# Graph transformer layer: polynomial attention, edge aggregation and top-two expert routing

A Trainium2 kernel in Tile, and a series of changes to it. Each change is traced through the code, then its result is given.

The kernel processes 6250 nodes of 256 channels as 49 row tiles, with eight heads of 32, so `V1` is 33, `FW` is 577 and `NB` is 5. It sorts the edges into 128-slot chunks in `es_d`. A first node pass normalizes `x`, keeps the scaled queries in `hold` and accumulates quadratic key features against values in the PSUM tile `gram`, which is scaled by `coef` into `wmix`. A second pass, `mix`, applies `wmix` to the query features, while gathered neighbour rows are multiplied by a selection matrix on TensorE and added by VectorE into `acc` at an offset loaded from `boff`. Tokens are then sorted by expert, run through gathered expert weights and normalized; dependencies on tiles and slot releases, tracked by the framework, order the engines and DMAs.

## The inputs

The reference program's inputs, by name, type and shape:

~~~text
x: float32 [6250, 256]
src: int32 [100000]
dst: int32 [100000]
edge_weight: float32 [100000]
L0_mix_Wqkv: float32 [768, 256]
L0_mix_bqkv: float32 [768]
L0_mix_Wproj: float32 [256, 256]
L0_mix_bproj: float32 [256]
L0_mix_temperature: float32 [1, 8, 1, 1]
L0_ffn_gate_w: float32 [256, 16]
L0_ffn_gate_b: float32 [16]
L0_ffn_w1: float32 [16, 256, 512]
L0_ffn_b1: float32 [16, 512]
L0_ffn_w2: float32 [16, 512, 256]
L0_ffn_b2: float32 [16, 256]
L0_ffn_gamma: float32 [256]
L0_ffn_beta: float32 [256]
~~~

## The kernel

This version passes the check below.

~~~python
from contextlib import ExitStack
import concourse.bass as bass
import concourse.tile as tile
from concourse import mybir
from concourse.bass import ds
from concourse.masks import make_identity
from concourse._compat import with_exitstack
F32 = mybir.dt.float32
I32 = mybir.dt.int32
U32 = mybir.dt.uint32
AF = mybir.ActivationFunctionType
ALU = mybir.AluOpType
AX = mybir.AxisListType
PSUM = bass.MemoryType.PSUM
DRAM = bass.MemoryType.DRAM
DVE = mybir.EngineType.DVE
P = 128
LN_EPS = 1e-5
NORM_EPS = 1e-12
GRP = 4
def n_chunks(items, bins):
    return (items + bins * (P - 1)) // P
@with_exitstack
def gps_kernel(ctx: ExitStack, tc: tile.TileContext, x, src, dst, ew, wqkvT, bqkv, wprojT, bproj,
               temp, gate_w, gate_b, wpack, b2, gamma, beta, out):
    nc = tc.nc
    N, C = x.shape
    H = temp.shape[1]
    D = C // H
    NE = gate_w.shape[1]
    ROW = wpack.shape[1]
    KC = C // P
    FF = next(f for f in range(P, 8192, P) if KC * f + (f // P) * C + f // P == ROW)
    NF = FF // P
    EP, EC = src.shape
    NT = (N + P - 1) // P
    CHE = n_chunks(EP * EC, NT)
    CHM = n_chunks(2 * N, NE)
    SCALE = float(D) ** 0.25
    ND = D // 2 + 1
    NQ = ND * D
    FW = NQ + D + 1
    NB = (FW + P - 1) // P
    HH = H // 2
    V1 = D + 1
    HPB = 512 // (NB * V1)
    assert C == KC * P and NQ == (NB - 1) * P + D and FW <= NB * P
    def rows_of(t):
        return min(P, N - t * P)
    groups = [list(range(g, min(g + GRP, NT))) for g in range(0, NT, GRP)]
    def rows_dma(eng, dram, sb, g, store):
        full = [t for t in g if rows_of(t) == P]
        if full:
            d = dram[full[0] * P:(full[-1] + 1) * P, :].rearrange("(t p) c -> p t c", p=P)
            s = sb[:, :len(full), :]
            eng.dma_start(d, s) if store else eng.dma_start(s, d)
        for t in g:
            r = rows_of(t)
            if r < P:
                d, s = dram[t * P:t * P + r, :], sb[:r, t - g[0], :]
                eng.dma_start(d, s) if store else eng.dma_start(s, d)
    const = ctx.enter_context(tc.tile_pool(name="const", bufs=1))
    dram = ctx.enter_context(tc.tile_pool(name="dram", bufs=1, space=DRAM))
    big = ctx.enter_context(tc.tile_pool(name="big", bufs=1))
    xn_d = dram.tile([N, C], F32, name="xn_d")
    es_d = dram.tile([P * CHE, 4], I32, name="es_d")
    xs_d = dram.tile([P * CHM, C], F32, name="xs_d")
    ys_d = dram.tile([P * CHM, C], F32, name="ys_d")
    ident = const.tile([P, P], F32, name="ident")
    make_identity(nc, ident)
    ones = const.tile([P, P], F32, name="ones")
    nc.vector.memset(ones, 1.0)
    before = const.tile([P, P], F32, name="before")
    nc.gpsimd.affine_select(out=before, in_=ones, pattern=[[1, P]], base=0, channel_multiplier=-1,
                            compare_op=ALU.is_gt, fill=0.0)
    iota = const.tile([P, P], F32, name="iota")
    nc.gpsimd.iota(iota, pattern=[[1, P]], base=0, channel_multiplier=0,
                   allow_small_or_imprecise_dtypes=True)
    pidx = const.tile([P, 1], F32, name="pidx")
    nc.gpsimd.iota(pidx, pattern=[[0, 1]], base=0, channel_multiplier=1,
                   allow_small_or_imprecise_dtypes=True)
    zeros = const.tile([P, 512], F32, name="zeros")
    nc.vector.memset(zeros, 0.0)
    def sort_slots(pool, ps_pool, binf, np_, m, nb, nch, slot):
        jidx = pool.tile([P, nch], F32, name="jidx")
        nc.gpsimd.iota(jidx, pattern=[[1, nch]], base=0, channel_multiplier=0,
                       allow_small_or_imprecise_dtypes=True)
        none = pool.tile([P, m], F32, name="none")
        nc.vector.memset(none, 0.0)
        cnt = pool.tile([P, nb], F32, name="cnt")
        for b in range(nb):
            hot = pool.tile([P, m], I32, name="hot", bufs=2)
            nc.vector.tensor_scalar(hot[:np_], binf, float(b), None, op0=ALU.is_equal)
            nc.vector.tensor_reduce(cnt[:np_, b:b + 1], hot[:np_], AX.X, ALU.add)
        tot = ps_pool.tile([P, nb], F32, name="sort_ps")
        nc.tensor.matmul(tot, ones[:np_, :], cnt[:np_, :], start=True, stop=True)
        nci = pool.tile([P, nb], I32, name="nci")
        nc.vector.tensor_scalar(nci, tot, float(P - 1), None, op0=ALU.add)
        nc.vector.tensor_scalar(nci, nci, 7, None, op0=ALU.logical_shift_right)
        nchunk = pool.tile([P, nb], F32, name="nchunk")
        nc.vector.tensor_copy(nchunk, nci)
        cend = pool.tile([P, nb], F32, name="cend")
        nc.vector.tensor_tensor_scan(cend, nchunk, zeros[:, :nb], 0.0, op0=ALU.add, op1=ALU.add)
        base = pool.tile([P, nb], F32, name="base")
        nc.vector.tensor_sub(base, cend, nchunk)
        pre = ps_pool.tile([P, nb], F32, name="sort_ps")
        nc.tensor.matmul(pre[:np_], before[:np_, :np_], cnt[:np_, :], start=True, stop=True)
        nc.vector.scalar_tensor_tensor(base[:np_], base[:np_], float(P), pre[:np_], op0=ALU.mult,
                                       op1=ALU.add)
        nc.vector.tensor_scalar(base[:np_], base[:np_], -1.0, None, op0=ALU.add)
        nc.vector.memset(slot, 0.0)
        for b in range(nb):
            hot = pool.tile([P, m], I32, name="hot", bufs=2)
            nc.vector.tensor_scalar(hot[:np_], binf, float(b), None, op0=ALU.is_equal)
            seen = pool.tile([P, m], F32, name="seen", bufs=2)
            nc.vector.tensor_tensor_scan(seen[:np_], hot[:np_], none[:np_],
                                         base[:np_, b:b + 1], op0=ALU.add, op1=ALU.add)
            nc.vector.copy_predicated(slot, hot[:np_], seen[:np_])
        col = ps_pool.tile([P, 1], F32, name="sort_ps")
        nc.tensor.matmul(col[:nb], cend[0:1, :], ones[0:1, 0:1], start=True, stop=True)
        cendc = pool.tile([P, 1], F32, name="cendc")
        nc.vector.tensor_copy(cendc[:nb], col[:nb])
        past = pool.tile([P, nch], F32, name="past")
        nc.vector.tensor_scalar(past[:nb], jidx[:nb], cendc[:nb], None, op0=ALU.is_ge)
        for j in range(0, nch, 512):
            w = min(512, nch - j)
            ps = ps_pool.tile([P, 512], F32, name="sort_ps")
            nc.tensor.matmul(ps[:, :w], ones[:nb, :], past[:nb, j:j + w], start=True, stop=True)
            yield j, w, ps
    nodes = ctx.enter_context(ExitStack())
    edge = nodes.enter_context(tc.tile_pool(name="edge", bufs=1))
    boff = edge.tile([1, CHE], I32, name="boff")
    erow = edge.tile([P, EC], I32, name="erow")
    zed = edge.tile([P, CHE * 4], I32, name="sorted", tag="sorted")
    nc.gpsimd.memset(zed, 0)
    nc.sync.dma_start(es_d.rearrange("(p j) k -> p (j k)", p=P), zed)
    load = edge.tile([P, EC, 4], I32, name="load", tag="sorted")
    with tc.tile_pool(name="sort", bufs=1) as sp, tc.tile_pool(name="sort_p", bufs=2, space=PSUM) as spp:
        srci = sp.tile([P, EC], I32, name="srci")
        dsti = sp.tile([P, EC], I32, name="dsti")
        ewf = sp.tile([P, EC], F32, name="ewf")
        nc.sync.dma_start(srci[:EP], src)
        nc.sync.dma_start(dsti[:EP], dst)
        nc.sync.dma_start(ewf[:EP], ew)
        bini = sp.tile([P, EC], I32, name="bini")
        nc.vector.tensor_scalar(bini[:EP], srci[:EP], 7, None, op0=ALU.logical_shift_right)
        binf = sp.tile([P, EC], F32, name="binf")
        nc.vector.tensor_copy(binf[:EP], bini[:EP])
        nc.vector.tensor_scalar(bini[:EP], srci[:EP], P - 1, None, op0=ALU.bitwise_and)
        nc.vector.tensor_copy(load[:EP, :, 0], dsti[:EP])
        nc.vector.tensor_copy(load[:EP, :, 1].bitcast(F32), bini[:EP])
        nc.vector.tensor_copy(load[:EP, :, 2].bitcast(F32), ewf[:EP])
        nc.vector.memset(load[:EP, :, 3], 0)
        slot = sp.tile([P, EC], F32, name="slot")
        for j, w, ps in sort_slots(sp, spp, binf[:EP], EP, EC, NT, CHE, slot[:EP]):
            nc.vector.tensor_scalar(boff[:, j:j + w], ps[0:1, :w], float(NT - 1), float(C),
                                    op0=ALU.min, op1=ALU.mult)
        sloti = sp.tile([P, EC], I32, name="sloti")
        nc.vector.tensor_copy(sloti[:EP], slot[:EP])
        lane = sp.tile([P, EC], I32, name="lane")
        nc.vector.tensor_scalar(lane[:EP], sloti[:EP], P - 1, None, op0=ALU.bitwise_and)
        nc.vector.tensor_scalar(sloti[:EP], sloti[:EP], 7, None, op0=ALU.logical_shift_right)
        nc.vector.scalar_tensor_tensor(erow[:EP], lane[:EP], float(CHE), sloti[:EP], op0=ALU.mult,
                                       op1=ALU.add)
    scattered = []
    for c in range(EC):
        i = nc.gpsimd.indirect_dma_start(
            out=es_d, out_offset=bass.IndirectOffsetOnAxis(ap=erow[:EP, c:c + 1], axis=0),
            in_=load[:EP, c, :], in_offset=None)
        tc.declare_no_dep(i.ins, group="edges", reason="each edge has a slot of its own")
        tc.add_to_no_dep_group("edges", i.ins)
        scattered.append(i)
    wq = const.tile([P, KC, 3 * C], F32, name="wq")
    nc.sync.dma_start(wq, wqkvT.rearrange("(k p) f -> p k f", p=P))
    wp = const.tile([P, KC, C], F32, name="wp")
    nc.sync.dma_start(wp, wprojT.rearrange("(k p) f -> p k f", p=P))
    gw = const.tile([P, KC, NE], F32, name="gw")
    nc.sync.dma_start(gw, gate_w.rearrange("(k p) f -> p k f", p=P))
    b2s = const.tile([NE, C], F32, name="b2s")
    nc.sync.dma_start(b2s, b2)
    def row_bcast(v, n, name):
        t = const.tile([P, n], F32, name=name)
        nc.sync.dma_start(t, bass.AP(tensor=v.tensor, offset=v.offset, ap=[[0, P], [1, n]]))
        return t
    bq = row_bcast(bqkv, 3 * C, "bq")
    bp = row_bcast(bproj, C, "bp")
    gb = row_bcast(gate_b, NE, "gb")
    gam = row_bcast(gamma, C, "gam")
    bet = row_bcast(beta, C, "bet")
    fac = const.tile([P, 2, H], F32, name="fac")
    nc.sync.dma_start(fac[:, 0], bass.AP(tensor=temp.tensor, offset=temp.offset, ap=[[0, P], [1, H]]))
    nc.vector.tensor_scalar(fac[:, 0], fac[:, 0], SCALE * SCALE, None, op0=ALU.mult)
    nc.vector.memset(fac[:, 1], SCALE)
    coef = const.tile([P, NB], F32, name="coef")
    nc.vector.memset(coef, 1.0 / N)
    nc.vector.memset(coef[0:D, 0:1], 0.5 / N)
    nc.vector.memset(coef[0:D, NB - 1:NB], 0.5 / N)
    nc.vector.memset(coef[D:2 * D, NB - 1:NB], SCALE ** 2 / N)
    nc.vector.memset(coef[2 * D:2 * D + 1, NB - 1:NB], SCALE ** 4 / N)
    hold = big.tile([P, NT, C], F32, name="hold")
    acc = big.tile([P, NT, C], F32, name="acc")
    wmix = const.tile([P, H, NB, V1], F32, name="wmix")
    def inv_std(pool, var, w):
        s = pool.tile([P, GRP], F32, name="std", bufs=2)
        nc.vector.tensor_scalar(s[:, :w], var, LN_EPS, None, op0=ALU.add)
        nc.scalar.activation(s[:, :w], s[:, :w], AF.Sqrt)
        nc.vector.reciprocal(s[:, :w], s[:, :w])
        return s
    def stats(mv, i, src_ap, r, pool):
        st = pool.tile([P, 6], F32, name="bst", bufs=3)
        nc.vector.bn_stats(st[:r], src_ap)
        nc.vector.bn_aggr(mv[:r, i, :], st[:r])
    def transposed(pool, ps_pool, src_ap, r, name, ps_name):
        ps = ps_pool.tile([P, KC, P], F32, name=ps_name)
        for k in range(KC):
            nc.tensor.transpose(ps[:, k, :r], src_ap[:, k * P:(k + 1) * P], ident[:r, :r])
        t = pool.tile([P, KC, P], F32, name=name, bufs=2)
        nc.scalar.copy(t[:, :, :r], ps[:, :, :r])
        return t
    def features(pool, ext, h0, r):
        f = pool.tile([P, HH, FW], F32, name="feat", bufs=2)
        e = ext[:r, h0:h0 + HH, :]
        nc.vector.tensor_tensor(
            bass.AP(tensor=f.tensor, offset=f.offset,
                    ap=[[f.ap[0][0], r], [FW, HH], [D, ND], [1, D]]),
            bass.AP(tensor=e.tensor, offset=e.offset,
                    ap=[e.ap[0], [e.ap[1][0], HH], [0, ND], [1, D]]),
            bass.AP(tensor=e.tensor, offset=e.offset,
                    ap=[e.ap[0], [e.ap[1][0], HH], [1, ND], [1, D]]),
            op=ALU.mult)
        nc.scalar.copy(f[:r, :, NQ:NQ + D], e[:, :, 0:D])
        nc.scalar.copy(f[:r, :, NQ + D:FW], ones[:r, :HH].rearrange("p (h o) -> p h o", o=1))
        return f
    work = nodes.enter_context(tc.tile_pool(name="work", bufs=2))
    with tc.tile_pool(name="pa_g", bufs=1, space=PSUM) as pg, \
            tc.tile_pool(name="pa", bufs=1, space=PSUM) as pa:
        gram = pg.tile([P, (H + HPB - 1) // HPB, 512], F32, name="gram")
        for b in range(gram.shape[1]):
            nc.tensor.matmul(gram[:, b, :], ones, zeros[:, :512], start=True, stop=False,
                             skip_group_check=True)
        for g in groups:
            xg = work.tile([P, GRP, C], F32, name="xg", bufs=3)
            rows_dma(nc.sync, x, xg, g, False)
            mv = work.tile([P, GRP, 2], F32, name="mv", bufs=2)
            if rows_of(g[-1]) < P:
                nc.vector.memset(mv, 1.0)
            for i, t in enumerate(g):
                stats(mv, i, xg[:rows_of(t), i, :], rows_of(t), work)
            rstd = inv_std(work, mv[:, :len(g), 1], len(g))
            for i, t in enumerate(g):
                r = rows_of(t)
                nc.vector.tensor_scalar(xg[:r, i, :], xg[:r, i, :], mv[:r, i, 0:1],
                                        rstd[:r, i:i + 1], op0=ALU.subtract, op1=ALU.mult)
            rows_dma(nc.sync, xn_d, xg, g, True)
            for i, t in enumerate(g):
                r = rows_of(t)
                xT = transposed(work, pa, xg[:r, i, :], r, "xT", "tp")
                qkv = pa.tile([P, 2, 512], F32, name="qkv", bufs=2)
                for k in range(KC):
                    nc.tensor.matmul(qkv[:r, 0, :2 * C], xT[:, k, :r], wq[:, k, :2 * C],
                                     start=k == 0, stop=k == KC - 1)
                for k in range(KC):
                    nc.tensor.matmul(qkv[:r, 1, :C], xT[:, k, :r], wq[:, k, 2 * C:],
                                     start=k == 0, stop=k == KC - 1)
                qk = work.tile([P, 2 * H, D], F32, name="qk")
                nc.vector.tensor_add(qk[:r].rearrange("p h d -> p (h d)"), qkv[:r, 0, :2 * C],
                                     bq[:r, :2 * C])
                v1 = work.tile([P, H, V1], F32, name="v1")
                nc.scalar.copy(v1[:r, :, 0:1], ones[:r, :H].rearrange("p (h o) -> p h o", o=1))
                nc.vector.tensor_add(v1[:r, :, 1:V1],
                                     qkv[:r, 1, :C].rearrange("p (h d) -> p h d", d=D),
                                     bq[:r, 2 * C:].rearrange("p (h d) -> p h d", d=D))
                sq = work.tile([P, 2 * H, D], F32, name="sq")
                nc.scalar.activation(sq[:r], qk[:r], AF.Square)
                nrm = work.tile([P, 2 * H], F32, name="nrm")
                nc.vector.tensor_reduce(nrm[:r], sq[:r], AX.X, ALU.add)
                nc.scalar.activation(nrm[:r], nrm[:r], AF.Sqrt)
                nc.vector.tensor_scalar(nrm[:r, :H], nrm[:r, :H], SCALE, None, op0=ALU.mult)
                nc.vector.tensor_scalar(nrm[:r], nrm[:r], NORM_EPS, None, op0=ALU.max)
                nc.vector.reciprocal(nrm[:r], nrm[:r])
                nc.vector.tensor_mul(nrm[:r], nrm[:r], fac[:r].rearrange("p a h -> p (a h)"))
                nc.vector.tensor_mul(hold[:r, t, :].rearrange("p (h d) -> p h d", d=D), qk[:r, :H, :],
                                     nrm[:r, :H, None].to_broadcast([r, H, D]))
                ext = work.tile([P, H, D + D // 2], F32, name="ext")
                nc.vector.tensor_mul(ext[:r, :, :D], qk[:r, H:, :],
                                     nrm[:r, H:, None].to_broadcast([r, H, D]))
                nc.scalar.copy(ext[:r, :, D:], ext[:r, :, :D // 2])
                for h0 in range(0, H, HH):
                    f = features(work, ext, h0, r)
                    for h in range(h0, h0 + HH):
                        for b in range(NB):
                            w = min(P, FW - b * P)
                            o = ((h % HPB) * NB + b) * V1
                            nc.tensor.matmul(gram[:w, h // HPB, o:o + V1],
                                             f[:r, h - h0, b * P:b * P + w], v1[:r, h, :],
                                             start=False, stop=t == NT - 1, skip_group_check=True)
        for bank in range(gram.shape[1]):
            n = min(HPB, H - bank * HPB)
            gv = gram[:, bank, :n * NB * V1].rearrange("p (h b e) -> p h b e", b=NB, e=V1)
            for b in range(NB):
                w = min(P, FW - b * P)
                nc.vector.tensor_scalar(wmix[:w, bank * HPB:bank * HPB + n, b, :], gv[:w, :, b, :],
                                        coef[:w, b:b + 1], None, op0=ALU.mult)
    with tc.tile_pool(name="pb", bufs=2, space=PSUM) as pb, \
            tc.tile_pool(name="gnn", bufs=3) as gp, tc.tile_pool(name="pgnn", bufs=2, space=PSUM) as pgn:
        def mix(t, xg, i):
            r = rows_of(t)
            ext = work.tile([P, H, D + D // 2], F32, name="ext")
            q = hold[:r, t, :].rearrange("p (h d) -> p h d", d=D)
            nc.scalar.copy(ext[:r, :, :D], q)
            nc.scalar.copy(ext[:r, :, D:], q[:, :, :D // 2])
            y = pb.tile([P, H, V1], F32, name="y", bufs=1)
            for h0 in range(0, H, HH):
                f = features(work, ext, h0, r)
                for h in range(h0, h0 + HH):
                    tp = pb.tile([P, NB - 1, P], F32, name="tp")
                    for b in range(NB - 1):
                        nc.tensor.transpose(tp[:, b, :r], f[:r, h - h0, b * P:(b + 1) * P],
                                            ident[:r, :r])
                    w = FW - (NB - 1) * P
                    tl = pb.tile([P, P], F32, name="tl")
                    nc.tensor.transpose(tl[:w, :r], f[:r, h - h0, (NB - 1) * P:], ident[:r, :r])
                    fT = work.tile([P, NB, P], F32, name="fT", bufs=3)
                    nc.scalar.copy(fT[:, :NB - 1, :r], tp[:, :, :r])
                    nc.scalar.copy(fT[:w, NB - 1, :r], tl[:w, :r])
                    for b in range(NB):
                        k = min(P, FW - b * P)
                        nc.tensor.matmul(y[:r, h, :], fT[:k, b, :r], wmix[:k, h, b, :],
                                         start=b == 0, stop=b == NB - 1)
            rec = work.tile([P, H, 1], F32, name="rec")
            nc.vector.reciprocal(rec[:r], y[:r, :, 0:1])
            o = work.tile([P, H, D], F32, name="o")
            nc.vector.tensor_mul(o[:r], y[:r, :, 1:V1], rec[:r].to_broadcast([r, H, D]))
            oT = transposed(work, pb, o[:r].rearrange("p h d -> p (h d)"), r, "xT", "tl")
            pj = pb.tile([P, C], F32, name="pj", bufs=1)
            for k in range(KC):
                nc.tensor.matmul(pj[:r], oT[:, k, :r], wp[:, k, :], start=k == 0, stop=k == KC - 1)
            nc.vector.tensor_add(xg[:r, i, :], xg[:r, i, :], bp[:r])
            nc.vector.tensor_add(hold[:r, t, :], pj[:r], xg[:r, i, :])
        sed = edge.tile([P, CHE, 4], I32, name="sed", tag="sorted")
        nc.sync.dma_start(sed, es_d.rearrange("(p j) k -> p j k", p=P))
        nc.vector.memset(acc, 0.0)
        accf = acc.rearrange("p t c -> p (t c)")
        for g in groups:
            xg = work.tile([P, GRP, C], F32, name="xg", bufs=3)
            rows_dma(nc.sync, x, xg, g, False)
            for i, t in enumerate(g):
                mix(t, xg, i)
        for j in range(CHE):
            m = gp.tile([P, C], F32, name="msg", bufs=8)
            nc.gpsimd.indirect_dma_start(
                out=m, out_offset=None, in_=xn_d,
                in_offset=bass.IndirectOffsetOnAxis(ap=sed[:, j, 0:1], axis=0))
            s = gp.tile([P, P], F32, name="sel", bufs=4)
            nc.vector.tensor_scalar(s, iota, sed[:, j, 1:2].bitcast(F32), sed[:, j, 2:3].bitcast(F32),
                                    op0=ALU.is_equal, op1=ALU.mult)
            ps = pgn.tile([P, C], F32, name="agg")
            nc.tensor.matmul(ps, s, m, start=True, stop=True)
            off = nc.values_load(boff[0:1, j:j + 1], engines=[DVE], min_val=0, max_val=(NT - 1) * C,
                                 skip_runtime_bounds_check_because="it is clamped to the last block")
            nc.vector.tensor_tensor(accf[:, ds(off, C)], accf[:, ds(off, C)], ps, op=ALU.add)
    nodes.close()
    work = ctx.enter_context(tc.tile_pool(name="work2", bufs=2))
    route = ctx.enter_context(tc.tile_pool(name="route", bufs=1))
    bins = route.tile([P, NT, 2], F32, name="bins")
    nc.vector.memset(bins, -1.0)
    top = route.tile([P, NT, 2], F32, name="top")
    nc.vector.memset(top, 0.0)
    slots = route.tile([P, NT, 2], I32, name="slots")
    widx = route.tile([P, CHM], I32, name="widx")
    gates = route.tile([P, NT, NE], F32, name="gates")
    zx = route.tile([P, 8, C], F32, name="zx")
    nc.vector.memset(zx, 0.0)
    for j in range(0, CHM, 8):
        w = min(8, CHM - j)
        nc.sync.dma_start(xs_d[j * P:(j + w) * P, :].rearrange("(j p) c -> p j c", p=P), zx[:, :w, :])
    with tc.tile_pool(name="pc", bufs=2, space=PSUM) as pc:
        for g in groups:
            mv = work.tile([P, GRP, 2], F32, name="mv", bufs=2)
            if rows_of(g[-1]) < P:
                nc.vector.memset(mv, 1.0)
            for i, t in enumerate(g):
                r = rows_of(t)
                nc.vector.tensor_add(hold[:r, t, :], hold[:r, t, :], acc[:r, t, :])
                stats(mv, i, hold[:r, t, :], r, work)
            rstd = inv_std(work, mv[:, :len(g), 1], len(g))
            for i, t in enumerate(g):
                r = rows_of(t)
                nc.vector.tensor_scalar(acc[:r, t, :], hold[:r, t, :], mv[:r, i, 0:1],
                                        rstd[:r, i:i + 1], op0=ALU.subtract, op1=ALU.mult)
                xT = transposed(work, pc, acc[:r, t, :], r, "xT", "tp")
                lg = pc.tile([P, NE], F32, name="lg")
                for k in range(KC):
                    nc.tensor.matmul(lg[:r], xT[:, k, :r], gw[:, k, :], start=k == 0,
                                     stop=k == KC - 1)
                ls = work.tile([P, NE], F32, name="ls")
                nc.vector.tensor_add(ls[:r], lg[:r], gb[:r])
                m8 = work.tile([P, 8], F32, name="m8")
                i8 = work.tile([P, 8], U32, name="i8")
                nc.vector.max(m8[:r], ls[:r])
                nc.vector.max_index(i8[:r], m8[:r], ls[:r])
                nc.vector.tensor_copy(top[:r, t, :], m8[:r, 0:2])
                nc.vector.tensor_copy(bins[:r, t, :], i8[:r, 0:2])
    nc.vector.tensor_sub(top[:, :, 1], top[:, :, 1], top[:, :, 0])
    nc.scalar.activation(top[:, :, 1], top[:, :, 1], AF.Exp)
    nc.vector.tensor_scalar(top[:, :, 0], top[:, :, 1], 1.0, None, op0=ALU.add)
    nc.vector.reciprocal(top[:, :, 0], top[:, :, 0])
    nc.vector.tensor_mul(top[:, :, 1], top[:, :, 1], top[:, :, 0])
    with tc.tile_pool(name="msort", bufs=1) as sp, tc.tile_pool(name="msort_p", bufs=2, space=PSUM) as spp:
        slot = sp.tile([P, 2 * NT], F32, name="slot")
        for j, w, ps in sort_slots(sp, spp, bins.rearrange("p t k -> p (t k)"), P, 2 * NT, NE, CHM, slot):
            ef = sp.tile([P, 512], F32, name="ef", bufs=2)
            nc.vector.tensor_scalar(ef[:, :w], ps[:, :w], float(NE - 1), float(P), op0=ALU.min,
                                    op1=ALU.mult)
            nc.vector.tensor_scalar(widx[:, j:j + w], ef[:, :w], pidx, None, op0=ALU.add)
        nc.vector.tensor_copy(slots.rearrange("p t k -> p (t k)"), slot)
        g1 = sp.tile([P, NT, NE], F32, name="g1")
        experts = iota[:, None, :NE].to_broadcast([P, NT, NE])
        for k, gt in ((0, gates), (1, g1)):
            nc.vector.tensor_tensor(gt, experts, bins[:, :, k:k + 1].to_broadcast([P, NT, NE]),
                                    op=ALU.is_equal)
            nc.vector.tensor_mul(gt, gt, top[:, :, k:k + 1].to_broadcast([P, NT, NE]))
        nc.vector.tensor_add(gates, gates, g1)
    for t in range(NT):
        r = rows_of(t)
        for k in range(2):
            i = nc.gpsimd.indirect_dma_start(
                out=xs_d, out_offset=bass.IndirectOffsetOnAxis(ap=slots[:r, t, k:k + 1], axis=0),
                in_=acc[:r, t, :], in_offset=None)
            tc.declare_no_dep(i.ins, group="tokens", reason="each token has slots of its own")
            tc.add_to_no_dep_group("tokens", i.ins)
    with tc.tile_pool(name="moe", bufs=3) as mp, tc.tile_pool(name="pm", bufs=2, space=PSUM) as pm:
        W2 = KC * FF
        B1 = W2 + NF * C
        for j in range(CHM):
            wt = mp.tile([P, ROW], F32, name="wt")
            nc.gpsimd.indirect_dma_start(
                out=wt, out_offset=None, in_=wpack,
                in_offset=bass.IndirectOffsetOnAxis(ap=widx[:, j:j + 1], axis=0))
            xc = mp.tile([P, C], F32, name="xc")
            nc.sync.dma_start(xc, xs_d[j * P:(j + 1) * P, :])
            xT = transposed(mp, pm, xc, P, "xcT", "tp")
            ph = pm.tile([P, NF, P], F32, name="ph")
            hT = mp.tile([P, NF, P], F32, name="hT", bufs=2)
            for f in range(NF):
                for k in range(KC):
                    nc.tensor.matmul(ph[:, f, :], wt[:, k * FF + f * P:k * FF + (f + 1) * P],
                                     xT[:, k, :], start=k == 0, stop=k == KC - 1)
                nc.scalar.activation(hT[:, f, :], ph[:, f, :], AF.Relu, bias=wt[:, B1 + f:B1 + f + 1])
            py = pm.tile([P, C], F32, name="py")
            for f in range(NF):
                nc.tensor.matmul(py, hT[:, f, :], wt[:, W2 + f * C:W2 + (f + 1) * C], start=f == 0,
                                 stop=f == NF - 1)
            yc = mp.tile([P, C], F32, name="yc")
            nc.vector.tensor_copy(yc, py)
            nc.sync.dma_start(ys_d[j * P:(j + 1) * P, :], yc)
    with tc.tile_pool(name="fin", bufs=2) as fp, tc.tile_pool(name="pe", bufs=2, space=PSUM) as pe:
        for g in groups:
            z = fp.tile([P, GRP, C], F32, name="z", bufs=3)
            mv = work.tile([P, GRP, 2], F32, name="mv", bufs=2)
            if rows_of(g[-1]) < P:
                nc.vector.memset(mv, 1.0)
            for i, t in enumerate(g):
                r = rows_of(t)
                gps = pe.tile([NE, P], F32, name="gps")
                nc.tensor.transpose(gps[:, :r], gates[:r, t, :], ident[:r, :r])
                gT = fp.tile([NE, P], F32, name="gT")
                nc.scalar.copy(gT[:, :r], gps[:, :r])
                pb2 = pe.tile([P, C], F32, name="pb2")
                nc.tensor.matmul(pb2[:r], gT[:, :r], b2s, start=True, stop=True)
                nc.vector.tensor_add(z[:r, i, :], pb2[:r], acc[:r, t, :])
                for k in range(2):
                    ye = fp.tile([P, C], F32, name="ye", bufs=6)
                    nc.gpsimd.indirect_dma_start(
                        out=ye[:r], out_offset=None, in_=ys_d,
                        in_offset=bass.IndirectOffsetOnAxis(ap=slots[:r, t, k:k + 1], axis=0))
                    nc.vector.scalar_tensor_tensor(z[:r, i, :], ye[:r], top[:r, t, k:k + 1],
                                                   z[:r, i, :], op0=ALU.mult, op1=ALU.add)
                stats(mv, i, z[:r, i, :], r, fp)
            rstd = inv_std(fp, mv[:, :len(g), 1], len(g))
            for i, t in enumerate(g):
                r = rows_of(t)
                nc.vector.tensor_scalar(z[:r, i, :], z[:r, i, :], mv[:r, i, 0:1], rstd[:r, i:i + 1],
                                        op0=ALU.subtract, op1=ALU.mult)
                nc.vector.tensor_mul(z[:r, i, :], z[:r, i, :], gam[:r])
                nc.vector.tensor_add(z[:r, i, :], z[:r, i, :], bet[:r])
                nc.vector.tensor_add(z[:r, i, :], z[:r, i, :], hold[:r, t, :])
            rows_dma(nc.sync, out, z, g, True)
def _edge_shape(n):
    p = next(p for p in range(P, 0, -1) if n % p == 0)
    return p, n // p
def kernel(x, src, dst, edge_weight, L0_mix_Wqkv, L0_mix_bqkv, L0_mix_Wproj, L0_mix_bproj,
           L0_mix_temperature, L0_ffn_gate_w, L0_ffn_gate_b, L0_ffn_w1, L0_ffn_b1, L0_ffn_w2,
           L0_ffn_b2, L0_ffn_gamma, L0_ffn_beta):
    import numpy as np
    import concourse.bacc as bacc
    from concourse.bass_utils import run_bass_kernel_spmd
    a = {k: np.asarray(v) for k, v in dict(
        x=x, src=src, dst=dst, ew=edge_weight, wqkv=L0_mix_Wqkv, bqkv=L0_mix_bqkv,
        wproj=L0_mix_Wproj, bproj=L0_mix_bproj, temp=L0_mix_temperature, gate_w=L0_ffn_gate_w,
        gate_b=L0_ffn_gate_b, w1=L0_ffn_w1, b1=L0_ffn_b1, w2=L0_ffn_w2, b2=L0_ffn_b2,
        gamma=L0_ffn_gamma, beta=L0_ffn_beta).items()}
    e, c, f = a["w1"].shape
    es = _edge_shape(a["src"].size)
    wpack = np.concatenate([
        a["w1"].reshape(e, c // P, P, f).transpose(0, 2, 1, 3).reshape(e * P, -1),
        a["w2"].reshape(e, f // P, P, c).transpose(0, 2, 1, 3).reshape(e * P, -1),
        a["b1"].reshape(e, f // P, P).transpose(0, 2, 1).reshape(e * P, -1)], axis=1)
    ins = [
        ("x", a["x"]), ("src", a["src"].reshape(es)), ("dst", a["dst"].reshape(es)),
        ("ew", a["ew"].reshape(es)), ("wqkvT", a["wqkv"].T), ("bqkv", a["bqkv"][None]),
        ("wprojT", a["wproj"].T), ("bproj", a["bproj"][None]), ("temp", a["temp"].reshape(1, -1)),
        ("gate_w", a["gate_w"]), ("gate_b", a["gate_b"][None]), ("wpack", wpack), ("b2", a["b2"]),
        ("gamma", a["gamma"][None]), ("beta", a["beta"][None])]
    nc = bacc.Bacc("TRN2", target_bir_lowering=False, num_devices=1)
    arrays, args = {}, []
    for name, v in ins:
        v = np.ascontiguousarray(v)
        arrays[f"in_{name}"] = v
        args.append(nc.dram_tensor(f"in_{name}", v.shape, mybir.dt.from_np(v.dtype),
                                   kind="ExternalInput").ap())
    args.append(nc.dram_tensor("out_0", a["x"].shape, F32, kind="ExternalOutput").ap())
    with tile.TileContext(nc) as tc:
        gps_kernel(tc, *args)
    r = run_bass_kernel_spmd(nc, [arrays], core_ids=[0])
    return r.results[0]["out_0"]
~~~

## The check

Each version is built for the chip and then run in the instruction-level simulator with its race detector on. The run must end, and the outputs must be finite and agree with the reference within bounds. A version can fail by a data race (a PSUM bank conflict among them), a semaphore race, a deadlock, NaN or inf, wrong values, a read of memory that it has not written, or a refusal by the build. The simulator fills memory that was never written with NaN and refuses most reads of bytes that still belong to an earlier tile. Tile gives a tile its slot at its first write; tiles of one tag take their slots in the order in which the code first writes them, while other ready work may be reordered; a deadlock over slots is found when the kernel is built.

## Change 1, to the kernel above

~~~diff
--- before.py
+++ after.py
@@ -44,6 +44,9 @@
     HH = H // 2
     V1 = D + 1
     HPB = 512 // (NB * V1)
+    MAIN = (NB - 1) * P
+    TAIL = FW - MAIN
+    assert MAIN == 512 and H // 2 * TAIL <= 512 and TAIL > 64
     assert C == KC * P and NQ == (NB - 1) * P + D and FW <= NB * P
     def rows_of(t):
         return min(P, N - t * P)
@@ -199,7 +202,7 @@
     nc.vector.memset(coef[2 * D:2 * D + 1, NB - 1:NB], SCALE ** 4 / N)
     hold = big.tile([P, NT, C], F32, name="hold")
     acc = big.tile([P, NT, C], F32, name="acc")
-    wmix = const.tile([P, H, NB, V1], F32, name="wmix")
+    wmix = const.tile([P, H // 2, 2, NB, V1], F32, name="wmix")
     def inv_std(pool, var, w):
         s = pool.tile([P, GRP], F32, name="std", bufs=2)
         nc.vector.tensor_scalar(s[:, :w], var, LN_EPS, None, op0=ALU.add)
@@ -218,7 +221,7 @@
         nc.scalar.copy(t[:, :, :r], ps[:, :, :r])
         return t
     def features(pool, ext, h0, r):
-        f = pool.tile([P, HH, FW], F32, name="feat", bufs=2)
+        f = pool.tile([P, HH, FW], F32, name="feat", tag="feat", bufs=2)
         e = ext[:r, h0:h0 + HH, :]
         nc.vector.tensor_tensor(
             bass.AP(tensor=f.tensor, offset=f.offset,
@@ -234,8 +237,8 @@
     work = nodes.enter_context(tc.tile_pool(name="work", bufs=2))
     with tc.tile_pool(name="pa_g", bufs=1, space=PSUM) as pg, \
             tc.tile_pool(name="pa", bufs=1, space=PSUM) as pa:
-        gram = pg.tile([P, (H + HPB - 1) // HPB, 512], F32, name="gram")
-        for b in range(gram.shape[1]):
+        gram = pg.tile([P, H // 2 + 1, 512], F32, name="gram")
+        for b in range(H // 2 + 1):
             nc.tensor.matmul(gram[:, b, :], ones, zeros[:, :512], start=True, stop=False,
                              skip_group_check=True)
         for g in groups:
@@ -255,7 +258,7 @@
             for i, t in enumerate(g):
                 r = rows_of(t)
                 xT = transposed(work, pa, xg[:r, i, :], r, "xT", "tp")
-                qkv = pa.tile([P, 2, 512], F32, name="qkv", bufs=2)
+                qkv = pa.tile([P, 2, 512], F32, name="qkv")
                 for k in range(KC):
                     nc.tensor.matmul(qkv[:r, 0, :2 * C], xT[:, k, :r], wq[:, k, :2 * C],
                                      start=k == 0, stop=k == KC - 1)
@@ -288,19 +291,27 @@
                 for h0 in range(0, H, HH):
                     f = features(work, ext, h0, r)
                     for h in range(h0, h0 + HH):
-                        for b in range(NB):
-                            w = min(P, FW - b * P)
-                            o = ((h % HPB) * NB + b) * V1
-                            nc.tensor.matmul(gram[:w, h // HPB, o:o + V1],
-                                             f[:r, h - h0, b * P:b * P + w], v1[:r, h, :],
-                                             start=False, stop=t == NT - 1, skip_group_check=True)
-        for bank in range(gram.shape[1]):
-            n = min(HPB, H - bank * HPB)
-            gv = gram[:, bank, :n * NB * V1].rearrange("p (h b e) -> p h b e", b=NB, e=V1)
-            for b in range(NB):
-                w = min(P, FW - b * P)
-                nc.vector.tensor_scalar(wmix[:w, bank * HPB:bank * HPB + n, b, :], gv[:w, :, b, :],
-                                        coef[:w, b:b + 1], None, op0=ALU.mult)
+                        p0, q = 64 * (h % 2), h // 2
+                        for ps, c0, c1 in ((gram[p0:p0 + V1, q, :MAIN], 0, MAIN),
+                                           (gram[p0:p0 + V1, H // 2, q * TAIL:(q + 1) * TAIL], MAIN, FW)):
+                            nc.tensor.matmul(ps, v1[:r, h, :], f[:r, h - h0, c0:c1], start=False,
+                                             stop=t == NT - 1, skip_group_check=True)
+        gsum = work.tile([P, H // 2 * FW], F32, name="gsum", tag="feat")
+        nc.scalar.copy(gsum, gram.rearrange("p b c -> p (b c)")[:, :H // 2 * FW])
+    with tc.tile_pool(name="pw", bufs=2, space=PSUM) as pw:
+        for p in range(2):
+            for q0 in range(0, H // 2, HPB):
+                n = min(HPB, H // 2 - q0)
+                wps = pw.tile([P, HPB, NB, V1], F32, name="wps")
+                for q in range(q0, q0 + n):
+                    for b in range(NB):
+                        c0, w = (q * MAIN + b * P, P) if b < NB - 1 else (H // 2 * MAIN + q * TAIL, TAIL)
+                        nc.tensor.transpose(wps[:w, q - q0, b, :], gsum[64 * p:64 * p + V1, c0:c0 + w],
+                                            ident[64 * p:64 * p + V1, 64 * p:64 * p + V1])
+                for b in range(NB):
+                    w = min(P, FW - b * P)
+                    nc.vector.tensor_scalar(wmix[:w, q0:q0 + n, p, b, :], wps[:w, :n, b, :],
+                                            coef[:w, b:b + 1], None, op0=ALU.mult)
     with tc.tile_pool(name="pb", bufs=2, space=PSUM) as pb, \
             tc.tile_pool(name="gnn", bufs=3) as gp, tc.tile_pool(name="pgnn", bufs=2, space=PSUM) as pgn:
         def mix(t, xg, i):
@@ -325,7 +336,7 @@
                     nc.scalar.copy(fT[:w, NB - 1, :r], tl[:w, :r])
                     for b in range(NB):
                         k = min(P, FW - b * P)
-                        nc.tensor.matmul(y[:r, h, :], fT[:k, b, :r], wmix[:k, h, b, :],
+                        nc.tensor.matmul(y[:r, h, :], fT[:k, b, :r], wmix[:k, h // 2, h % 2, b, :],
                                          start=b == 0, stop=b == NB - 1)
             rec = work.tile([P, H, 1], F32, name="rec")
             nc.vector.reciprocal(rec[:r], y[:r, :, 0:1])
~~~

The change swaps the operands of the Gram matmuls so that `v1` is stationary, packs two heads into partition halves of a larger `gram`, and transposes the copy `gsum` into a five-dimensional `wmix`. Two things are to be checked: whether each head's accumulation in `gram` keeps its own partitions and columns, and whether the `pw` loops fill every `wmix` element that `mix` reads.

`p0, q = 64 * (h % 2), h // 2` gives eight heads two partition bases and four values of `q`. A head writes 33 partitions, 0 to 32 or 64 to 96: 512 columns in bank `q`, and 65 tail columns of bank 4 from `q * TAIL`. Heads sharing a bank therefore sit in different quadrants, or in disjoint tail columns. The only `start=True` into `gram` is the seed over `zeros`, which writes 0 to all 128 partitions. The Trainium skill's page "PSUM — Partial Sum Buffer" keeps the accumulate bits per quadrant and column, so each `start=False` matmul adds to its own sum.

With `gram` at five banks, `tp` at one and the single `qkv` at two, the first pass fits the eight PSUM banks. `gsum` takes 4 * 512 + 4 * 65 = 2308 columns, all written by the seed. The `pw` loops run `p` over 0 and 1, and `q0` over 0 with `n` 3 and over 3 with `n` 1, so eight heads times five `b` make 40 blocks. Each has 128 rows, or 65 for the last `b`, the same `k` that `mix` reads at `h // 2, h % 2`. A `wps` tile holds 495 words, within one bank. Every element read has been written.

Verdict: it passes the check.

Result: the version passed the check.

## Change 2, on top of change 1

~~~diff
--- before.py
+++ after.py
@@ -343,33 +343,43 @@
             o = work.tile([P, H, D], F32, name="o")
             nc.vector.tensor_mul(o[:r], y[:r, :, 1:V1], rec[:r].to_broadcast([r, H, D]))
             oT = transposed(work, pb, o[:r].rearrange("p h d -> p (h d)"), r, "xT", "tl")
-            pj = pb.tile([P, C], F32, name="pj", bufs=1)
+            pj = pb.tile([P, C], F32, name="pj", tag="tl")
             for k in range(KC):
                 nc.tensor.matmul(pj[:r], oT[:, k, :r], wp[:, k, :], start=k == 0, stop=k == KC - 1)
             nc.vector.tensor_add(xg[:r, i, :], xg[:r, i, :], bp[:r])
-            nc.vector.tensor_add(hold[:r, t, :], pj[:r], xg[:r, i, :])
+            return nc.vector.tensor_add(hold[:r, t, :], pj[:r], xg[:r, i, :])
         sed = edge.tile([P, CHE, 4], I32, name="sed", tag="sorted")
-        nc.sync.dma_start(sed, es_d.rearrange("(p j) k -> p j k", p=P))
+        nc.gpsimd.dma_start(sed, es_d.rearrange("(p j) k -> p j k", p=P))
         nc.vector.memset(acc, 0.0)
         accf = acc.rearrange("p t c -> p (t c)")
-        for g in groups:
-            xg = work.tile([P, GRP, C], F32, name="xg", bufs=3)
-            rows_dma(nc.sync, x, xg, g, False)
-            for i, t in enumerate(g):
-                mix(t, xg, i)
-        for j in range(CHE):
+        def fetch(j):
             m = gp.tile([P, C], F32, name="msg", bufs=8)
             nc.gpsimd.indirect_dma_start(
                 out=m, out_offset=None, in_=xn_d,
                 in_offset=bass.IndirectOffsetOnAxis(ap=sed[:, j, 0:1], axis=0))
-            s = gp.tile([P, P], F32, name="sel", bufs=4)
+            s = gp.tile([P, P], F32, name="sel", bufs=6)
             nc.vector.tensor_scalar(s, iota, sed[:, j, 1:2].bitcast(F32), sed[:, j, 2:3].bitcast(F32),
                                     op0=ALU.is_equal, op1=ALU.mult)
-            ps = pgn.tile([P, C], F32, name="agg")
+            return m, s
+        def add(j, m, s):
+            ps = pgn.tile([P, C], F32, name="agg", bufs=3)
             nc.tensor.matmul(ps, s, m, start=True, stop=True)
             off = nc.values_load(boff[0:1, j:j + 1], engines=[DVE], min_val=0, max_val=(NT - 1) * C,
                                  skip_runtime_bounds_check_because="it is clamped to the last block")
             nc.vector.tensor_tensor(accf[:, ds(off, C)], accf[:, ds(off, C)], ps, op=ALU.add)
+        first, fetched, added = NT // 3, [], 0
+        for g in groups:
+            xg = work.tile([P, GRP, C], F32, name="xg", bufs=3)
+            rows_dma(nc.sync, x, xg, g, False)
+            for i, t in enumerate(g):
+                last = mix(t, xg, i)
+                upto = max(0, CHE * (t + 1 - first) // (NT - first))
+                with tc.issue_after(last.ins):
+                    while added < upto:
+                        while len(fetched) < min(added + 5, CHE):
+                            fetched.append(fetch(len(fetched)))
+                        add(added, *fetched[added])
+                        added += 1
     nodes.close()
     work = ctx.enter_context(tc.tile_pool(name="work2", bufs=2))
     route = ctx.enter_context(tc.tile_pool(name="route", bufs=1))
~~~

The change interleaves message aggregation with the `mix` calls through `fetch` and `add`, moves the `sed` load to the gpsimd queue, puts `pj` under tag `tl`, and widens `sel` and `agg`. Two things are to be checked: whether the PSUM pools open beside `mix` fit eight banks, and whether the look-ahead of `fetch` under `issue_after` always leaves a releasable `msg` and `sel` slot.

PSUM has eight banks of 2 KiB per partition, and each tile is padded to whole banks. In `pb`, `y` has one slot of 264 words, `tp` two of 512 words, and tag `tl` two. The largest tiles of `tl`, the transposes for `oT` and `pj`, hold 256 words, so a slot is one bank. That is 1 + 2 + 2 = 5. `agg` with `bufs=3` takes three more, and eight banks hold them all.

`while len(fetched) < min(added + 5, CHE)` lets `fetch(k)` run only when `added` is at least `k - 4`. Four earlier chunks at most then lack their matmul, against eight `msg` and six `sel` slots; every older pair has its last reader, the matmul in `add`, earlier in the code. An `agg` tile is read inside its own `add`, and in `mix` each `tl` tile, `pj` included, has its last reader in the code before the next is written. `issue_after` only puts the block's VectorE instructions behind `last`, which was traced before them and waits for nothing in the block. All edges point to earlier code, so a slot can always be released, and at `t` = 48 `upto` equals `CHE`.

Verdict: it passes the check.

Result: the version passed the check.

## Change 3, on top of change 1

~~~diff
--- before.py
+++ after.py
@@ -349,15 +349,10 @@
             nc.vector.tensor_add(xg[:r, i, :], xg[:r, i, :], bp[:r])
             nc.vector.tensor_add(hold[:r, t, :], pj[:r], xg[:r, i, :])
         sed = edge.tile([P, CHE, 4], I32, name="sed", tag="sorted")
-        nc.sync.dma_start(sed, es_d.rearrange("(p j) k -> p j k", p=P))
+        nc.gpsimd.dma_start(sed, es_d.rearrange("(p j) k -> p j k", p=P))
         nc.vector.memset(acc, 0.0)
         accf = acc.rearrange("p t c -> p (t c)")
-        for g in groups:
-            xg = work.tile([P, GRP, C], F32, name="xg", bufs=3)
-            rows_dma(nc.sync, x, xg, g, False)
-            for i, t in enumerate(g):
-                mix(t, xg, i)
-        for j in range(CHE):
+        def gather(j):
             m = gp.tile([P, C], F32, name="msg", bufs=8)
             nc.gpsimd.indirect_dma_start(
                 out=m, out_offset=None, in_=xn_d,
@@ -370,6 +365,16 @@
             off = nc.values_load(boff[0:1, j:j + 1], engines=[DVE], min_val=0, max_val=(NT - 1) * C,
                                  skip_runtime_bounds_check_because="it is clamped to the last block")
             nc.vector.tensor_tensor(accf[:, ds(off, C)], accf[:, ds(off, C)], ps, op=ALU.add)
+        first, done = NT // 3, 0
+        for g in groups:
+            xg = work.tile([P, GRP, C], F32, name="xg", bufs=3)
+            rows_dma(nc.sync, x, xg, g, False)
+            for i, t in enumerate(g):
+                mix(t, xg, i)
+                upto = max(0, CHE * (t + 1 - first) // (NT - first))
+                for j in range(done, upto):
+                    gather(j)
+                done = upto
     nodes.close()
     work = ctx.enter_context(tc.tile_pool(name="work2", bufs=2))
     route = ctx.enter_context(tc.tile_pool(name="route", bufs=1))
~~~

The change turns the aggregation loop into `gather`, calls it in batches after each `mix`, and issues the `sed` load from the gpsimd queue. Two things are to be checked: whether `done` and `upto` cover each of the `CHE` chunks exactly once, and whether the slots of `msg`, `sel` and `agg` can be released in the new order between `mix` calls.

With `NT` = 49, `first, done = NT // 3, 0` sets `first` to 16, and `upto` is `CHE * (t - 15) // 33`, held at 0 while `t` is below 16. It never falls as `t` grows, and at `t` = 48 it is `CHE * 33 // 33`, which is `CHE`. Each batch is `range(done, upto)` and ends with `done = upto`, so the ranges join without gap or overlap and every chunk is gathered once.

Inside `gather`, the matmul into `ps` is the last reader of `m` and `s`, and the addition into `accf` is the last reader of `ps`. A call thus contains every release of its own tiles, and a later call waits only for earlier code. `mix` allocates from `work` and `pb`, never from `gp` or `pgn`, and does not touch `acc`, so no slot is held across the two. The banks are `y` 1, `tp` 2, `tl` 2, `pj` 1 and `agg` 2, eight in all. The `sed` load is outside group "edges", so its read of `es_d` waits for the scatters' completion, whichever queue issues it.

Verdict: it passes the check.

Result: the version passed the check.

## Change 4, on top of change 3

~~~diff
--- before.py
+++ after.py
@@ -258,7 +258,7 @@
             for i, t in enumerate(g):
                 r = rows_of(t)
                 xT = transposed(work, pa, xg[:r, i, :], r, "xT", "tp")
-                qkv = pa.tile([P, 2, 512], F32, name="qkv")
+                qkv = pa.tile([P, 2, 512], F32, name="qkv", bufs=2)
                 for k in range(KC):
                     nc.tensor.matmul(qkv[:r, 0, :2 * C], xT[:, k, :r], wq[:, k, :2 * C],
                                      start=k == 0, stop=k == KC - 1)
~~~

The change gives the `qkv` tile of the first node pass two buffers where it had the pool's default of one. Two things are to be checked: whether each `qkv` slot is reused only after the additions into `qk` and `v1` have read it, and whether `gram`, `tp` and `qkv` together fit the eight PSUM banks.

The matmuls write `qkv[:r, 0, :2 * C]` and `qkv[:r, 1, :C]`, and exactly two VectorE additions read them, one into `qk` and one into `v1`. A slot's release depends on every accessor of its tile, so with two slots the third node tile's first matmul would wait for both additions of the first. Those additions wait for nothing later, so the reuse is ordered.

The Trainium skill's page "PSUM — Partial Sum Buffer" gives eight banks of 2 KiB per partition. `gram` is `[P, H // 2 + 1, 512]`; with eight heads that is five banks of 512 words, held by pool `pg` for the whole pass. Pool `pa` opens in the same `with` statement and has three banks to draw on. Its `tp` tile of 256 words is padded to one bank. A `qkv` tile is 2 * 512 words, 4 KiB, hence two banks, and `bufs=2` makes four. `pa` therefore asks for 1 + 4 = 5 banks where three remain, a total of ten against eight. The pool cannot be placed and the build stops there.

Verdict: the build refuses it.

Result: the version was refused by the build.

~~~text
ValueError: Not enough space for pool "pa" with 10 kb per partition, max_allocated=0 in MemoryType.PSUM. There was 3 banks left
  Pool allocated at kernel.py:239
  line 540, in kernel: gps_kernel(tc, *args)
~~~

## Change 5, on top of change 2

~~~diff
--- before.py
+++ after.py
@@ -343,7 +343,7 @@
             o = work.tile([P, H, D], F32, name="o")
             nc.vector.tensor_mul(o[:r], y[:r, :, 1:V1], rec[:r].to_broadcast([r, H, D]))
             oT = transposed(work, pb, o[:r].rearrange("p h d -> p (h d)"), r, "xT", "tl")
-            pj = pb.tile([P, C], F32, name="pj", tag="tl")
+            pj = pb.tile([P, C], F32, name="pj", bufs=1)
             for k in range(KC):
                 nc.tensor.matmul(pj[:r], oT[:, k, :r], wp[:, k, :], start=k == 0, stop=k == KC - 1)
             nc.vector.tensor_add(xg[:r, i, :], xg[:r, i, :], bp[:r])
~~~

The change takes `pj` out of tag `tl` and gives it a tag of its own with one buffer. Two things are to be checked: whether `y`, `tp`, `tl`, `pj` and `agg` together fit the eight PSUM banks, and whether the single `pj` slot is released by the addition into `hold` before the next `mix` writes it.

Each PSUM tile is padded to whole banks of 2 KiB, and a partition has eight. Pool `pb` has `bufs=2` by default. `y` holds 8 * 33 = 264 words with `bufs=1`, one bank. `tp` holds 4 * 128 words in two slots, two banks. `tl` also serves the transposes for `oT`, up to 256 words in two slots, two banks. `pj` under its own tag adds 256 words in one slot, padded to a bank. `pb` thus takes 1 + 2 + 2 + 1 = 6 banks and leaves two.

Pool `pgnn` opens in the same `with` statement and serves only `agg`. A tile `[P, C]` of 256 words is padded to a bank, and `bufs=3` in `add` asks for three. The sum is nine against eight, so `pgnn` finds one bank too few and the build stops.

The single `pj` slot is in order by itself: its only reader is `return nc.vector.tensor_add(hold[:r, t, :], pj[:r], xg[:r, i, :])`, and the next `mix` would wait for that addition. The bank count alone refuses the kernel.

Verdict: the build refuses it.

Result: the version was refused by the build.

~~~text
ValueError: Not enough space for pool "pgnn" with 6 kb per partition, max_allocated=0 in MemoryType.PSUM. There was 2 banks left
  Pool allocated at kernel.py:316
  line 545, in kernel: gps_kernel(tc, *args)
~~~

## Change 6, on top of change 2

~~~diff
--- before.py
+++ after.py
@@ -258,7 +258,7 @@
             for i, t in enumerate(g):
                 r = rows_of(t)
                 xT = transposed(work, pa, xg[:r, i, :], r, "xT", "tp")
-                qkv = pa.tile([P, 2, 512], F32, name="qkv")
+                qkv = pa.tile([P, 2, 512], F32, name="qkv", bufs=2)
                 for k in range(KC):
                     nc.tensor.matmul(qkv[:r, 0, :2 * C], xT[:, k, :r], wq[:, k, :2 * C],
                                      start=k == 0, stop=k == KC - 1)
~~~

The change sets `bufs=2` on the `qkv` tile, so that two tiles of projections can be live at once in pool `pa`. Two things are to be checked: whether pools `pg` and `pa` together stay within the PSUM banks available, and whether the `qkv` matmuls of one node tile wait for the readers of the slot they reuse.

`gram` is declared `[P, H // 2 + 1, 512]`, so with eight heads pool `pg` holds five banks of 512 fp32 words each. A partition has eight banks of 2 KiB, which leaves three for pool `pa`, open at the same time. `pa` serves two tags in the node loop. `tp`, made in `transposed` as `[P, KC, P]`, is 256 words and is padded to one bank in its single slot. `qkv` is `[P, 2, 512]`, 4 KiB or two banks a tile, and `bufs=2` reserves two such tiles, four banks. The pool's size is thus 1 + 4 = 5 banks, and 5 + 5 = 10 exceeds eight. Pool `pa` is two banks short, so the build cannot place it.

The waits would have been right. The additions into `qk` and `v1` are the only readers of a `qkv` tile, the release of its slot depends on both, and the matmuls of the node tile two steps later would wait for that release. No instruction gets that far, since the memory for the slots does not exist.

Verdict: the build refuses it.

Result: the version was refused by the build.

~~~text
ValueError: Not enough space for pool "pa" with 10 kb per partition, max_allocated=0 in MemoryType.PSUM. There was 3 banks left
  Pool allocated at kernel.py:239
  line 545, in kernel: gps_kernel(tc, *args)
~~~
